# A change to a kernel

A Trainium2 kernel in raw Bass. Each change is traced through the code before it is run; then its result is given, and at the end why.

## The inputs

From the reference program:

~~~python
kernel_name = 'mk_flamingo_gated_d1_seqx_r2_9f6bb4'
~~~

The reference program's inputs, by name, type and shape:

~~~text
x: float32 [2, 2048, 512]
ctx_1024: float32 [2, 154, 512]
g_xattn: float32 [1]
g_ffn: float32 [1]
L0_xattn_wq: float32 [512, 1024]
L0_xattn_wk: float32 [512, 1024]
L0_xattn_wv: float32 [512, 1024]
L0_xattn_wo: float32 [1024, 512]
L0_xattn_bo: float32 [512]
L0_xattn_w1: float32 [512, 2048]
L0_xattn_b1: float32 [2048]
L0_xattn_w2: float32 [2048, 512]
L0_xattn_b2: float32 [512]
L0_xattn_ln1_g: float32 [512]
L0_xattn_ln1_b: float32 [512]
L0_xattn_ln2_g: float32 [512]
L0_xattn_ln2_b: float32 [512]
L0_ffn_Wg: float32 [8, 512]
L0_ffn_W1: float32 [8, 512, 2048]
L0_ffn_b1: float32 [8, 2048]
L0_ffn_W2: float32 [8, 2048, 512]
L0_ffn_b2: float32 [8, 512]
~~~

## The kernel

This version passes the check below. Parts that the changes do not touch are left out, as marked.

~~~python
from contextlib import ExitStack
import concourse.bass as bass
from concourse import mybir
F32 = mybir.dt.float32
F16 = mybir.dt.float16
I32 = mybir.dt.int32
U32 = mybir.dt.uint32
ALU = mybir.AluOpType
ACT = mybir.ActivationFunctionType
AX = mybir.AxisListType.X
P = 128
RSQRT_MAGIC = 1597463007.0
EPS = 1e-5
L2_FLOOR = 1e-24
WS = 256.0
XS = 64.0
HS = 32.0
QK_BACK = 1.0 / (WS * XS)
Y_BACK = 1.0 / (WS * HS)
RAW_RING = 4
DENSE_RING = 3
MW_RING = 4
class Chain:
    def __init__(self, eng, sem):
        self.eng, self.sem, self.n = eng, sem, 0
    def __call__(self, ins):
        self.n += 1
        ins.then_inc(self.sem, 1)
    def wait(self):
        if self.n:
            self.eng.wait_ge(self.sem, self.n)
    def reset(self):
        self.wait()
        if self.n:
            self.eng.sem_clear(self.sem)
        self.n = 0
DENSE = 8
SLOTS = 32
HALVES = 6
HALF_DENSE = 4
ITEMS = [(0, (0,)), (1, (0,)), (2, (0,)), (2, (1,)), (0, (1,)), (1, (1,))] + [(e, (0, 1)) for e in range(3, 8)]
PHASES = DENSE + len(ITEMS)
GROUPS = 8
STEPS = 8
AUX = {"A", "B", "C", "D", "E", "F", "G", "L", "pt", "k", "tt", "cp", "M"}
AUX_ACT = {"A", "B", "C", "D", "E", "G"}
START = (0, 6, 11, 16)
ROUTE = (11, 17, 22, 28)
FRONT = ("m0 m1 D0 E0 A1 N2 W0 W1 W2 W3 B1 W4 W5 W6 W7 C1 r0 r1 F0 D1 E1 A2 N3 u0 f0 Q2 B2 C2 F1 G0 D2 E2 A3 m2 f1 Q3 B3 C3 F2 G1 "
# ... lines 50 to 58 left out
        elif e[0] in "ru":
# ... lines 60 to 63 left out
def turn_tiles(i):
    return [2 * (i % 2), 2 * (i % 2) + 1] if i < HALVES else [0, 1, 2, 3]
# ... lines 66 to 73 left out
    def load(e, m, g, slot, *used):
        nonlocal ring
        order.append((e, m, ring))
        at.setdefault((g, slot), []).append(len(order) - 1)
        ring += 1
        for i in used:
            use[DENSE + i, m] = len(order) - 1
# ... lines 81 to 93 left out
def group_order(g):
    return [4, 5, 6, 7, 0, 1, 2, 3] if g == DENSE + 3 else list(range(GROUPS))
def phase_events(g):
    at = [[] for _ in range(SLOTS)]
    def put(p, *events):
        at[p] += events
    def lists(e, b, p):
        for n in range(4):
            put(p + n, ("O", e, b, n))
        put(p + 6, ("M", e, b))
# ... lines 104 to 208 left out
CONV, CONV_AT, CONV_USE = conversions()
def build(nc, t):
    x_d, ctx_d = t["x"], t["ctx_1024"]
    B, S, D = x_d.shape
    CTX = ctx_d.shape[1]
    INNER = t["L0_xattn_wq"].shape[1]
    MLP = t["L0_xattn_w1"].shape[1]
    E = t["L0_ffn_Wg"].shape[0]
    K = D // P
    CT = INNER // P
    FT = MLP // P
    HD = 64
    NT = B * S // P
    TB = S // P
    CHUNKS = NT // 4
    HALF = CHUNKS // 2
    TOPK = 256
    REST = CTX - P
# ... lines 227 to 229 left out
    z_rows = [nc.dram_tensor(f"z_scratch{b}", (S, 2 * D), F16, kind="Internal").ap() for b in range(B)]
    wp_rows = nc.dram_tensor("wp_scratch", (P, 8192), F16, kind="Internal").ap()
    W1_d, W2_d = t["L0_ffn_W1"], t["L0_ffn_W2"]
    PRO = prologue_schedule()
    PLAN = [phase_events(g) for g in range(PHASES)]
    def walk():
        for g in range(PHASES):
            for p in range(SLOTS):
                yield from PLAN[g][p]
    AUX_ORDER = [e for e in PRO if e[0] in AUX] + [e for e in walk() if e[0] in AUX]
    U = {e: n for n, e in enumerate(AUX_ORDER)}
    A = {e: n for n, e in enumerate(e for e in AUX_ORDER if e[0] in AUX_ACT)}
    PRO_BANK = {"A": ("ph", 0), "G": ("ph", 0), "F": ("ph", 1), "B": ("pa", 0), "C": ("pa", 1), "D": ("py", 2), "E": ("py", 3)}
    LISTS = [e for e in walk() if e[0] == "M"]
    LIST_AT = {e[1:]: n for n, e in enumerate(LISTS)}
# ... lines 245 to 247 left out
    def batches(g):
        return (0, 1) if g < DENSE else ITEMS[g - DENSE][1]
    def tokens(g):
        return 4 * P if len(batches(g)) == 2 else 2 * P
    def x_half(g):
        if g < DENSE:
            return g % 2, 0
        i = g - DENSE
        return (i // 2 % 2, 2 * P * (i % 2)) if i < HALVES else ((i + 1) % 2, 0)
    def y_banks(g):
        return [0, 1, 2, 3] if tokens(g) == 4 * P else turn_tiles(g - DENSE)
# ... lines 259 to 271 left out
    def staging(i):
        return (i // 2 % 2, i % 2) if i < HALVES else ((i + 1) % 2, None)
    PRE = [sum(len(turn_tiles(k)) for k in range(i)) for i in range(len(ITEMS) + 1)]
    RING_END = {}
# ... lines 276 to 280 left out
    with ExitStack() as ctx:
        def sb(name, shape, dt=F32):
            return ctx.enter_context(nc.sbuf_tensor("sb_" + name, shape, dt))
        def sem(name):
            return ctx.enter_context(nc.semaphore(name))
        WQP = sb("wq_wp0", [P, 4 * 4096], F16)
# ... lines 287 to 289 left out
        def cols(ap, at, n, k):
            return ap[:, at:at + n].rearrange("p (k n) -> p k n", k=k)
# ... lines 292 to 301 left out
        ARENA = sb("arena", [P, 4 * 2048])
# ... lines 303 to 308 left out
        QX = sb("qb_xh", [P, 3 * D])
        qb = QX[:, 0:2 * D].rearrange("p (h n) -> p h n", h=2)
        xh = QX[:, 2 * D:3 * D]
        xs = W2[:, 3 * 4096:4 * 4096].bitcast(F32).rearrange("p (j n) -> p j n", j=4)
        xn = sb("xn", [P, D])
        xT = sb("xT", [P, 2, K, P], F16)
        sq = sb("sq", [P, D])
        QREG = sb("qreg", [P, 2048])
# ... lines 317 to 319 left out
        HREG = sb("hreg", [P, 2048])
# ... lines 321 to 325 left out
        def two(c, j):
            return j % 2 if c == CHUNKS - 1 else 0
        def z_slot(c, j):
            return (z[:, 0, :], sq[:, :])[two(c, j)]
        def z_parts(c, j):
            return (z[:, 1, :], xn[:, :])[two(c, j)].bitcast(F16)
        def zT_slot(c, j):
            turned = zT[:, :, :].rearrange("p k n -> p (k n)").bitcast(F16).rearrange("p (h k n) -> p h k n", h=2, k=K)
            return (turned, xT[:, :, :, :])[two(c, j)]
        def z_turn(c, j):
            return 16 * (2 * c + j // 2 + 1)
# ... lines 337 to 346 left out
        PV = sb("wg_vals", [P, D])
# ... lines 348 to 382 left out
        trash = [PV[:, :].bitcast(mybir.dt.uint8), QX[:, 1024:1536].bitcast(mybir.dt.uint8)]
        x_parts = WP1[:, 4096:5120]
        q_parts = WP1[:, 5120:7168]
        n_parts = WP1[:, 7168:8192]
        onehot = QREG[:, :].bitcast(F16).rearrange("p (i n) -> p i n", i=TB)
        zg = xin[:, :, :].rearrange("p j n -> p (j n)").bitcast(F16).rearrange("p (j n) -> p j n", j=4)
        mraw = [WP1[:, i * 4096:(i + 1) * 4096].bitcast(F32) for i in range(2)]
        mw = [WQP[:, i * 4096:(i + 1) * 4096] for i in range(MW_RING)]
        def prob_of(b):
            return prob[:, b * TB:(b + 1) * TB, :]
        def out_tiles(i):
            a, h = staging(i)
            return [acc[a][:, n if h is None else 2 * h + n, :] for n in range(len(turn_tiles(i)))]
        py = ctx.enter_context(nc.psum_tensor("py", [P, 4, 512], F32))
        ph = ctx.enter_context(nc.psum_tensor("ph", [P, 2, 512], F32))
        pa = ctx.enter_context(nc.psum_tensor("pa", [P, 2, 512], F32))
        def bank_for(e):
            if e in PRO:
                name, q = PRO_BANK[e[0]]
                return {"ph": ph, "pa": pa, "py": py}[name][:, q, :]
            return pa[:, U[e] % 2, :]
# ... lines 404 to 432 left out
        xn_norm = sem("xn_normed")
# ... lines 434 to 438 left out
        sq_used = sem("sq_used")
        x_hi, x_lo, s_xT = sem("x_high"), sem("x_split"), sem("x_turned")
        q_hi, q_lo, s_qT = sem("q_high"), sem("q_split"), sem("q_turned")
        n_hi, n_lo, s_nT = sem("xn_high"), sem("xn_split"), sem("xn_turned")
        z_hi, z_lo = sem("z_high"), sem("z_split")
        s_zT = [sem(f"z_turned{j}") for j in range(2)]
        s_tT = [sem(f"token_turned{q}") for q in range(4)]
# ... lines 446 to 456 left out
        dve = sem("dve_chain")
# ... lines 458 to 478 left out
        def rows_of(w, k):
            return w[k * P:(k + 1) * P, :]
# ... lines 481 to 484 left out
        KV_PIECES, Q_PIECES = 2 * K, 3 * K
        def raw_view(i):
            return raw[i % RAW_RING]
# ... lines 488 to 492 left out
        def dense_view(i):
            r = draw[i % DENSE_RING]
            return r.rearrange("p (k n) -> p k n", k=K) if i % 2 == 0 else r
        def conv_up(n):
            e, m, r = CONV[n]
            if r is None:
                return [w1[i][:, :, m * 2 * P:(m + 1) * 2 * P] for i in range(2)]
            return [mw[r % MW_RING][:, i * 1024:(i + 1) * 1024].rearrange("p (k n) -> p k n", k=K) for i in range(2)]
        def conv_down(n):
            e, m, r = CONV[n]
            if r is None:
                return [w2[i][:, 2 * m:2 * m + 2, :] for i in range(2)]
            return [mw[r % MW_RING][:, 2048 + i * 1024:3072 + i * 1024].rearrange("p (f n) -> p f n", f=2) for i in range(2)]
        def raw_up(n):
            return mraw[n % 2][:, 0:1024].rearrange("p (k n) -> p k n", k=K)
        def raw_down(n):
            return mraw[n % 2][:, 1024:2048].rearrange("p (f n) -> p f n", f=2)
        def kv_list():
            out = []
            for name, *i in PRO:
                i = i[-1]
                if name == "c":
                    out += [(name, 0), (name, 1), (name, 2)]
                if name in ("K", "V"):
                    out += [(name, i, 0), (name, i, 1)]
                elif name in ("t", "m", "W"):
                    out.append((name, i))
            return out
        KV = {e: n for n, e in enumerate(kv_list())}
        def kv_at(e):
            return KV[e] % 4 if e[0] not in ("m", "W") else KV[e] % (4 if e[0] == "W" and e[1] >= 10 else 2)
# ... lines 524 to 532 left out
        KV_ACT = {e: n for n, e in enumerate(e for e in kv_list() if e[0] in ("t", "K", "W"))}
        def row0(c, j):
            return c * (4 * P) + j * P
        def b1m_of(e, f):
            return b1m[:, e * FT + f:e * FT + f + 1]
        def f_of(g, s):
            return 2 * group_order(g)[s // 2] + s % 2
        block = ctx.enter_context(nc.Block())
        @block.sync
        def _(sp):
            def load_piece(i):
                if i >= RAW_RING:
                    sp.wait_ge(raw_lo, i - RAW_RING + 1)
                sp.dma_start(raw_view(i), pieces[i][0]).then_inc(s_raw[i % RAW_RING], 16)
            def load_x(c, j):
                if c:
                    sp.wait_ge(x_used, 4 * c + j - 3)
                sp.dma_start(xin[:, j, :], x_rows[row0(c, j):row0(c, j) + P, :]).then_inc(s_x[j], 16)
            def load_dense(i):
                if i < DENSE_RING:
                    sp.wait_ge(kv_done, KV["t", i] + 1)
                else:
                    sp.wait_ge(dn_lo, i - DENSE_RING + 1)
                sp.dma_start(dense_view(i), dense[i][0]).then_inc(s_dn[i % DENSE_RING], 16)
# ... lines 557 to 605 left out
            def store_xa(c):
                for j in range(4):
                    sp.wait_ge(y_evac, EVAC[c, j])
                    sp.dma_start(out_rows[row0(c, j):row0(c, j) + P, :], acc[c % 2][:, j, :]).then_inc(s_out[c % 2][j], 16)
            def store_z(c, j):
                sp.wait_ge(z_lo, 4 * c + j + 1)
                at = row0(c % HALF, j)
                sp.dma_start(z_rows[c // HALF][at:at + P, :], z_parts(c, j)).then_inc(s_zst[j % 2], 16)
            def turn_z(c, j):
                if c == CHUNKS - 1 and j == 1:
                    sp.wait_ge(pe_aux, U["C", c, 3] + 1)
                elif c == CHUNKS - 1 and j > 1:
                    sp.wait_ge(pe_aux, U["L", c, j - 2] + 1)
                elif c or j:
                    n = 4 * c + j - 1
                    sp.wait_ge(pe_aux, U["L", n // 4, n % 4] + 1)
                sp.dma_start_transpose(out=zT_slot(c, j).rearrange("p h k n -> p (h k) n"),
                                       in_=z_parts(c, j)).then_inc(s_zT[j % 2], 16)
            def load_b2(i):
                if i >= 2:
                    sp.wait_ge(pre_done, PRE[i - 1])
                else:
                    sp.wait_ge(xh_ready, 4 * CHUNKS)
                e = ITEMS[i][0]
                sp.dma_start(mb2[i % 2], t["L0_ffn_b2"][e:e + 1, :].broadcast_to([P, D])).then_inc(s_mb2[i % 2], 16)
            def turn_x(c, j):
                n, before = 4 * (c - 1) + j, 4 * c + j - 1
                sp.wait_ge(x_lo, n + 1)
                sp.wait_ge(pe_aux, U["C", before // 4, before % 4] + 1)
                sp.dma_start_transpose(out=xT[:, :, :, :].rearrange("p h k n -> p (h k) n"), in_=x_parts).then_inc(s_xT, 16)
            def turn_q(c, j):
                n, before = 4 * (c - 1) + j, 4 * c + j - 1
                sp.wait_ge(q_lo, n + 1)
                sp.wait_ge(pe_aux, U["F", before // 4, before % 4] + 1)
                sp.dma_start_transpose(out=qT[:, :, :, :].rearrange("p h c n -> p (h c) n"), in_=q_parts).then_inc(s_qT, 16)
            def both_parts(buf):
                return ARENA[:, buf * 4096 + 2048:buf * 4096 + 4096].bitcast(F16).rearrange("p (k n) -> p k n", k=2 * K)
            def turn_xn(c, j):
                sp.wait_ge(n_lo, 4 * (c - 1) + j + 1)
                if c >= 2:
                    sp.wait_ge(h_ready, FT * (c - 1))
                sp.dma_start_transpose(out=both_parts(c % 2)[:, :, j * P:(j + 1) * P], in_=n_parts).then_inc(s_nT, 16)
            def turn_tokens(i, q):
                buf, at = x_half(DENSE + i)
                at += P * turn_tiles(i).index(q)
                sp.wait_ge(s_g[q], GATHERED[i, q])
                readers = [g for g in range(DENSE + i) if x_half(g)[0] == buf and 0 <= at - x_half(g)[1] < tokens(g)]
                sp.wait_ge(h_ready, FT * (readers[-1] + 1))
                sp.dma_start_transpose(out=both_parts(buf)[:, :, at:at + P], in_=zg[:, q, :]).then_inc(s_tT[q], 16)
# ... lines 655 to 692 left out
        def _(pool):
# ... lines 694 to 707 left out
            pool.iota(bits[:, 3:4], pattern=[[0, 1]], base=0, channel_multiplier=1,
                      allow_small_or_imprecise_dtypes=True).then_inc(s_pool0, 1)
            pool.iota(xh[:, 0:P].bitcast(I32), pattern=[[1, P]], base=P, channel_multiplier=-1,
                      allow_small_or_imprecise_dtypes=True).then_inc(s_pool0, 1)
            for i in (2, 3):
# ... lines 713 to 719 left out
            def norm_affine(c, j):
                pool.wait_ge(normed, 4 * c + j + 1)
                ch(pool.tensor_tensor(xh, xh, g1r, ALU.mult))
                ch.wait()
                pool.tensor_tensor(xh, xh, b1r, ALU.add).then_inc(xh_ready, 1)
            def add_bo(c, j):
                pool.wait_ge(q_made, 4 * c + j + 1)
                pool.tensor_tensor(qb[:, j % 2, :], qb[:, j % 2, :], bor, ALU.add).then_inc(qb_ready, 1)
            def x1_affine(c, j):
                a = acc[c % 2][:, j, :]
                pool.wait_ge(x_used, 4 * c + j + 1)
                pool.tensor_tensor(a, a, tb2r, ALU.add).then_inc(acc_ready, 1)
                pool.wait_ge(xn_norm, 4 * c + j + 1)
                ch(pool.tensor_tensor(xn[:, :], xn[:, :], g2r, ALU.mult))
                ch.wait()
                pool.tensor_tensor(xn[:, :], xn[:, :], b2r, ALU.add).then_inc(xn_ready, 1)
            def widen(b):
                pool.wait_ge(tk_prob, b + 1)
                if b:
                    pool.wait_ge(xn_ready, 4 * CHUNKS)
                else:
                    pool.wait_ge(s_wst, 16)
                for n in range(4):
                    pool.tensor_copy(rep[b][:, 512 * n:512 * n + 512].rearrange("p (t c e) -> p t c e", t=4, c=P // E),
                                     prob_of(b)[:, 4 * n:4 * n + 4, :].unsqueeze(2).broadcast_to([P, 4, P // E, E])
                                     ).then_inc(tk_wide, 1)
            def gather(i):
                e, of = ITEMS[i]
                pool.wait_ge(tk_ids, max(LIST_AT[e, b] for b in of) + 1)
                for s in range(2):
                    pool.wait_ge(s_zst[s], 32 * (HALF if of == (0,) else CHUNKS))
                for n, q in enumerate(turn_tiles(i)):
                    if i < 2:
                        pool.wait_ge(x_used, 4 * CHUNKS)
                    else:
                        before = max(k for k in range(i) if q in turn_tiles(k))
                        pool.wait_ge(s_tT[q], GATHERED[before, q])
                    at = 2 * of[0] + n
                    pool.indirect_dma_start(
                        out=zg[:, q, :], out_offset=None, in_=z_rows[at // 2][:, :],
                        in_offset=bass.IndirectOffsetOnAxis(ap=ids[:, e, at:at + 1], axis=0),
                        bounds_check=S - 1, oob_is_err=False).then_inc(s_g[q], 16)
            def scatter(i):
                e, of = ITEMS[i]
                if i == 0:
                    for j in range(4):
                        for k in range(2):
                            pool.wait_ge(s_out[k][j], 16 * HALF)
                for q in range(4):
                    if SCATTERED[i][q]:
                        pool.wait_ge(s_sc[q], 16 * SCATTERED[i][q])
                for n, (q, y) in enumerate(zip(turn_tiles(i), out_tiles(i))):
                    at = 2 * of[0] + n
                    pool.wait_ge(y_evac, EVAC[DENSE + i, y_banks(DENSE + i)[n]])
                    pool.indirect_dma_start(
                        out=out_rows[:, :], out_offset=bass.IndirectOffsetOnAxis(ap=rows_out[:, e, at:at + 1], axis=0),
                        in_=y, in_offset=None, bounds_check=B * S - 1, oob_is_err=True,
                        compute_op=ALU.add).then_inc(s_sc[q], 16)
            def gated_bias(i):
                a, h = staging(i)
                pool.wait_ge(s_mb2[i % 2], 16 * (i // 2 + 1))
                if i < 4 and h == 0:
                    for k in range(4):
                        pool.wait_ge(s_out[a][k], 16 * HALF)
                elif i >= 4:
                    for k in range(4):
                        pool.wait_ge(s_sc[k], 16 * SCATTERED[i - 1][k])
                e, of = ITEMS[i]
                pool.wait_ge(tk_ids, max(LIST_AT[e, b] for b in of) + 1)
                for n, y in enumerate(out_tiles(i)):
                    at = 2 * of[0] + n
                    pool.tensor_tensor(y, mb2[i % 2], gsb[:, e, at:at + 1].broadcast_to([P, D]), ALU.mult).then_inc(pre_done, 1)
            def event(name, *i):
                if name == "N":
                    norm_affine(*i)
                elif name == "pre":
                    gated_bias(*i)
                elif name == "Q":
                    add_bo(*i)
                elif name == ("F" if i[0] else "f"):
                    x1_affine(*i)
                elif name == "gather":
                    gather(*i)
                elif name == "px":
                    widen(*i)
            pool.wait_ge(s_crow, 2)
            norm_affine(0, 0)
            add_bo(0, 0)
            pool.wait_ge(pe_kv, KV["V", 2, 1] + 1)
            pool.memset(mT[:, :, :, :].rearrange("p b c n -> p (b c n)"), 0.0).then_inc(s_mz, 1)
            for e in PRO:
                if e[0] in ("N", "Q", "f") and e not in (("N", 0, 0), ("Q", 0, 0)):
                    event(*e)
            norm_affine(1, 0)
            add_bo(1, 0)
            for g in range(PHASES):
                for p in range(SLOTS):
                    for e in PLAN[g][p]:
                        event(*e)
                if g >= DENSE:
                    scatter(g - DENSE)
                ch.reset()
        @block.scalar
        def _(act):
            def piece_hi(i):
                act.wait_ge(s_raw[i % RAW_RING], 16 * (i // RAW_RING + 1))
                dst = pieces[i][1][0]
                act.activation(dst, raw_view(i), ACT.Copy, scale=WS).then_inc(raw_hi, 1)
            def dense_hi(i):
                act.wait_ge(s_dn[i % DENSE_RING], 16 * (i // DENSE_RING + 1))
                act.activation(dense[i][1][0], dense_view(i), ACT.Copy, scale=WS).then_inc(dn_hi, 1)
            def kv_piece(name, i):
# ... lines 832 to 836 left out
                elif name == "K":
                    for h in range(2):
                        act.wait_ge(pe_kv, KV[name, i, h] + 1)
                        if i or h:
                            act.wait_ge(kv_sq, 2 * i + h)
                        act.activation(xn[:, :], py[:, KV[name, i, h] % 4, :], ACT.Square).then_inc(act_kv, 1)
                elif name == "W":
                    act.wait_ge(pe_kv, KV[name, i] + 1)
                    act.activation(wp[i // CT][0][:, i % CT, :], py[:, kv_at((name, i)), :], ACT.Copy,
                                   scale=WS).then_inc(act_kv, 1)
            def aux_hi(e, dst, scale=1.0):
                src = bank_for(e)
                act.wait_ge(pe_aux, U[e] + 1)
                if len(dst.shape) == 3:
                    src = src.rearrange("p (k n) -> p k n", k=dst.shape[1])
                act.activation(dst, src, ACT.Copy, scale=scale).then_inc(act_aux, 1)
            def square(e, n):
                act.wait_ge(pe_aux, U[e] + 1)
                if n:
                    act.wait_ge(sq_used, n)
                act.activation(sq[:, :], bank_for(e), ACT.Square).then_inc(act_aux, 1)
            def event(e):
# ... lines 859 to 868 left out
                elif name == "a":
                    n = 4 * i[0] + i[1] - 4
                    act.wait_ge(xh_ready, n + 5)
                    act.wait_ge(s_xT if n else s_wst, 16 * max(n, 1))
                    act.activation(x_parts[:, 0:D], xh, ACT.Copy).then_inc(x_hi, 1)
                elif name == "d":
                    n = 4 * i[0] + i[1] - 4
# ... lines 876 to 878 left out
                elif name == "g":
                    n = 4 * i[0] + i[1] - 4
                    act.wait_ge(xn_ready, n + 5)
                    act.wait_ge(s_nT if n else s_wst, 16 * max(n, 1))
                    act.activation(n_parts[:, 0:D], xn[:, :], ACT.Copy).then_inc(n_hi, 1)
                elif name == "Z":
                    c, j = i
                    act.wait_ge(z_ready, 4 * c + j + 1)
                    if c == CHUNKS - 1 and j == 1:
                        act.wait_ge(n_lo, 4 * (CHUNKS - 1))
                    elif c or j:
                        n = 4 * c + j - (2 if c == CHUNKS - 1 and j > 1 else 1)
                        act.wait_ge(s_zst[n % 2], z_turn(n // 4, n % 4))
                        act.wait_ge(s_zT[n % 2], z_turn(n // 4, n % 4))
                    act.activation(z_parts(c, j)[:, 0:D], z_slot(c, j), ACT.Copy).then_inc(z_hi, 1)
                elif name == "ex":
                    act.wait_ge(tk_sub, i[0] + 1)
# ... lines 896 to 955 left out
        def _(v):
            ch = Chain(v, dve)
            TT, TS, STT = v.tensor_tensor, v.tensor_scalar, v.scalar_tensor_tensor
            def rsqrt(n, out):
                a, y, w = (nwt[:, i, 0:n] for i in range(3))
                ch.wait()
                ch(TS(y.bitcast(I32), a.bitcast(I32), -0.5, RSQRT_MAGIC, ALU.mult, ALU.add))
                for k in range(3):
                    ch.wait()
                    ch(TT(w, y, y, ALU.mult))
                    ch.wait()
                    ch(STT(w, w, -0.5, a, ALU.mult, ALU.mult))
                    ch.wait()
                    ch(STT(out if k == 2 else y, w, 1.5, y, ALU.add, ALU.mult))
                ch.wait()
            def piece_lo(i):
                v.wait_ge(raw_hi, i + 1)
                hi, lo = pieces[i][1]
                STT(lo, raw_view(i), WS, hi, ALU.mult, ALU.subtract).then_inc(raw_lo, 1)
            def dense_lo(i):
                v.wait_ge(dn_hi, i + 1)
                hi, lo = dense[i][1]
                STT(lo, dense_view(i), WS, hi, ALU.mult, ALU.subtract).then_inc(dn_lo, 1)
            def bank(src, like):
                return src.rearrange("p (k n) -> p k n", k=like.shape[1]) if len(like.shape) == 3 else src
            def aux_lo(e, hi, lo, scale=None):
                src = bank_for(e)
                v.wait_ge(act_aux, A[e] + 1)
                if scale is None:
                    TT(lo, bank(src, lo), hi, ALU.subtract).then_inc(aux_done, 1)
                else:
                    STT(lo, bank(src, lo), scale, hi, ALU.mult, ALU.subtract).then_inc(aux_done, 1)
            def sum_squares(e, h):
                v.wait_ge(act_aux, A[e] + 1)
                v.tensor_reduce(nwt[:, 0, 8 * h:8 * h + 8], sq[:, :].rearrange("p (h d) -> p h d", d=HD),
                                AX, ALU.add).then_inc(sq_used, 1)
            def normalise_heads(sums, n_sq, src, dst, scale, free):
                v.wait_ge(sums, n_sq)
                ch(TS(nwt[:, 0, :], nwt[:, 0, :], scale, L2_FLOOR * WS * XS * WS * XS * scale, ALU.mult, ALU.max))
                rsqrt(16, nwt[:, 1, :])
                for h in range(2):
                    TT(dst[h].rearrange("p (h d) -> p h d", d=HD),
                       src[h].rearrange("p (h d) -> p h d", d=HD),
                       nwt[:, 1, 8 * h:8 * h + 8].unsqueeze(2).broadcast_to([P, 8, HD]),
                       ALU.mult).then_inc(free, 1)
            def row_stats(c, j):
                if c == 1:
                    v.wait_ge(s_xs, 16)
                else:
                    v.wait_ge(s_x[j], (c + 1) * 16)
                ch(v.bn_stats(st[:, j, :], (xs if c == 1 else xin)[:, j, :]))
            def x_stats():
                ch.wait()
                for j in range(4):
                    ch(v.bn_aggr(mv[:, j, :], st[:, j, :]))
                ch.wait()
                ch(TS(nwt[:, 0, 0:4], mv[:, :, 1], EPS, None, ALU.add))
                rsqrt(4, stat[:, 1, :])
            def norm_stats():
                ch(TT(stat[:, 5, :], stat[:, 1, :], stat[:, 1, :], ALU.mult))
                ch.wait()
                ch(TT(stat[:, 5, :], stat[:, 5, :], mv[:, :, 1], ALU.mult))
                ch.wait()
                ch(TS(nwt[:, 0, 0:4], stat[:, 5, :], EPS, None, ALU.add))
                rsqrt(4, stat[:, 6, :])
                ch(STT(stat[:, 2, :], stat[:, 1, :], XS, stat[:, 6, :], ALU.mult, ALU.mult))
                ch.wait()
            def pair_stats(h):
                a, b = 2 * h, 2 * h + 2
                ch.wait()
                ch(TS(nwt[:, 0, 0:2], mv[:, a:b, 1], EPS, None, ALU.add))
                rsqrt(2, stat[:, 1, a:b])
                ch(TT(stat[:, 5, a:b], stat[:, 1, a:b], stat[:, 1, a:b], ALU.mult))
                ch.wait()
                ch(TT(stat[:, 5, a:b], stat[:, 5, a:b], mv[:, a:b, 1], ALU.mult))
                ch.wait()
                ch(TS(nwt[:, 0, 0:2], stat[:, 5, a:b], EPS, None, ALU.add))
                rsqrt(2, stat[:, 6, a:b])
                ch(STT(stat[:, 2, a:b], stat[:, 1, a:b], XS, stat[:, 6, a:b], ALU.mult, ALU.mult))
                ch.wait()
            def make_q(c, j):
                if j >= 2:
                    v.wait_ge(xn_norm, 4 * c + j - 1)
                TS(qb[:, j % 2, :], xin[:, j, :], mv[:, j, 0:1], stat[:, 1, j:j + 1], ALU.subtract,
                   ALU.mult).then_inc(q_made, 1)
            def norm_x(c, j):
                v.wait_ge(s_x[j], 16 * (c + 1))
                TS(xh, xin[:, j, :], mv[:, j, 0:1], stat[:, 2, j:j + 1], ALU.subtract,
                   ALU.mult).then_inc(normed, 1)
            def add_attention(e):
                _, c, j = e
                x1, a = qb[:, j % 2, :], acc[c % 2][:, j, :]
                v.wait_ge(pe_aux, U[e] + 1)
                v.wait_ge(qb_ready, 4 * c + j + 1)
                STT(x1, bank_for(e), QK_BACK, x1, ALU.mult, ALU.add).then_inc(aux_done, 1)
                v.wait_ge(aux_done, U[e] + 1)
                if c >= 2:
                    v.wait_ge(s_out[c % 2][j], 16 * (c // 2))
                STT(a, x1, gate[:, 2:3], xin[:, j, :], ALU.mult, ALU.add).then_inc(x_used, 1)
            def norm_attention(c, j):
                x1 = qb[:, j % 2, :]
                ch(v.bn_stats(st2[:, :], x1))
                ch.wait()
                ch(v.bn_aggr(mv2[:, :], st2[:, :]))
                ch.wait()
                a, y, w, a2 = nwt[:, 0, 0:1], nwt[:, 1, 0:1], nwt[:, 2, 0:1], nwt[:, 2, 1:2]
                ch(TS(a, mv2[:, 1:2], EPS, 1.0 / (XS * XS), ALU.add, ALU.mult))
                ch(TS(a2, mv2[:, 1:2], EPS, -0.5 / (XS * XS), ALU.add, ALU.mult))
                ch.wait()
                ch(TS(y.bitcast(I32), a.bitcast(I32), -0.5, RSQRT_MAGIC, ALU.mult, ALU.add))
                for k in range(3):
                    ch.wait()
                    ch(TS(w, y, a2, y, ALU.mult, ALU.mult))
                    ch.wait()
                    ch(TS(stat[:, 7, 0:1] if k == 2 else y, w, 1.5, y, ALU.add, ALU.mult))
                ch.wait()
                TS(xn[:, :], x1, mv2[:, 0:1], stat[:, 7, 0:1], ALU.subtract, ALU.mult).then_inc(xn_norm, 1)
            def x_part(c, j):
                n = 4 * (c - 1) + j
                v.wait_ge(x_hi, n + 1)
                TT(x_parts[:, D:2 * D], xh, x_parts[:, 0:D], ALU.subtract).then_inc(x_lo, 1)
            def q_part(c, j):
                n = 4 * (c - 1) + j
                v.wait_ge(q_hi, n + 1)
                TT(q_parts[:, INNER:2 * INNER], QREG[:, 0:INNER], q_parts[:, 0:INNER], ALU.subtract).then_inc(q_lo, 1)
            def xn_part(c, j):
                n = 4 * (c - 1) + j
                v.wait_ge(n_hi, n + 1)
                TT(n_parts[:, D:2 * D], xn[:, :], n_parts[:, 0:D], ALU.subtract).then_inc(n_lo, 1)
            def z_part(c, j):
                v.wait_ge(z_hi, 4 * c + j + 1)
                TT(z_parts(c, j)[:, D:2 * D], z_slot(c, j), z_parts(c, j)[:, 0:D], ALU.subtract).then_inc(z_lo, 1)
            def y_stats(c, j):
                v.wait_ge(y_evac, EVAC[c, j])
                ch(v.bn_stats(st[:, j, :], acc[c % 2][:, j, :]))
                ch.wait()
                ch(v.bn_aggr(mv3[:, j, :], st[:, j, :]))
            def y_deviations():
                ch.wait()
                ch(TS(nwt[:, 0, 0:4], mv3[:, :, 1], EPS, 1.0 / (XS * XS), ALU.add, ALU.mult))
                rsqrt(4, stat[:, 4, :])
            def make_z(c, j):
                if c == CHUNKS - 1 and j > 1:
                    v.wait_ge(z_lo, 4 * c + j - 1)
                elif (c or j) and not (c == CHUNKS - 1 and j == 1):
                    v.wait_ge(z_lo, 4 * c + j)
                TS(z_slot(c, j), acc[c % 2][:, j, :], mv3[:, j, 0:1], stat[:, 4, j:j + 1],
                   ALU.subtract, ALU.mult).then_inc(z_ready, 1)
            def shifted(b):
                n = U["L", HALF * b + HALF - 1, 3]
                v.wait_ge(aux_done, n + 1)
                lg = logit[:, b * TB:(b + 1) * TB, :]
                ch(v.tensor_reduce(smx[:, 0, :], lg, AX, ALU.max))
                ch.wait()
                TT(prob_of(b), lg, smx[:, 0, :].unsqueeze(2).broadcast_to([P, TB, E]),
                   ALU.subtract).then_inc(tk_sub, 1)
            def softmax(b):
                v.wait_ge(tk_exp, b + 1)
                ch(v.tensor_reduce(smx[:, 1, :], prob_of(b), AX, ALU.add))
                ch.wait()
                ch(v.reciprocal(smx[:, 0, :], smx[:, 1, :]))
                ch.wait()
                TT(prob_of(b), prob_of(b), smx[:, 0, :].unsqueeze(2).broadcast_to([P, TB, E]),
                   ALU.mult).then_inc(tk_prob, 1)
            T, cand, taken = (bits[:, i:i + 1] for i in range(3))
            def shift_of(k):
                return 4 * (STEPS - 1 - k)
            def compare(b, k):
                if k == 0:
                    v.wait_ge(aux_done, U["pt", b, 3] + 1)
                ch.wait()
                ch(TS(trash[b], rep[b], (cand if k else steps[:, 0:1]).bitcast(F32), None,
                      ALU.is_ge, ALU.add, accum_out=count[:, :]))
                ch.wait()
                TS(enough[:, 0:1], count[:, :], float(TOPK), None, ALU.is_ge).then_inc(tk_cnt, 1)
            def start_search(e):
                _, b, n = e
                v.wait_ge(pe_aux, U[e] + 1)
                if n == 0:
                    ch(v.memset(T, 0))
                v.tensor_copy(rep[b][:, 512 * n:512 * n + 512], bank_for(e)).then_inc(aux_done, 1)
            def search_step(e):
                _, b, k = e
                v.wait_ge(pe_aux, U[e] + 1)
                TS(taken, bank_for(e)[:, 0:1], -1.0, float(1 << shift_of(k)), ALU.add, ALU.mult).then_inc(aux_done, 1)
                v.wait_ge(aux_done, U[e] + 1)
                ch.wait()
                ch(TT(T, T, taken, ALU.bitwise_or))
                ch.wait()
                if k + 1 < STEPS:
                    ch(TT(cand, T, steps[:, k + 1:k + 2], ALU.bitwise_or))
            def by_tile(a):
                return a.rearrange("p (t e) -> p t e", t=TB)
            def mark(e):
# ... lines 1150 to 1152 left out
                T3 = by_tile(bank_for(e)[:, 0:P])
                TT(by_tile(masks[:, 0, :]), prob_of(b), T3, ALU.is_gt)
                TT(by_tile(masks[:, 1, :]), prob_of(b), T3, ALU.is_equal).then_inc(aux_done, 1)
                ch(v.tensor_copy(by_tile(vals[:, cs, 0]), tile_id[:, :].unsqueeze(2).broadcast_to([P, TB, E])))
                ch(TS(ps, prob_of(b).rearrange("p t e -> p (t e)"), 2.0 ** 14, None, ALU.mult))
                ch.wait()
                ch(v.tensor_copy(vals[:, cs, 1], ps))
                ch.wait()
                ch(TT(vals[:, cs, 2], ps, vals[:, cs, 1], ALU.subtract))
            def positions(e):
                b = e[1]
# ... lines 1164 to 1170 left out
                need3 = need[:, :].unsqueeze(1).broadcast_to([P, TB, E])
                ch(TT(by_tile(eqs), by_tile(pre[:, 1, :]), need3, ALU.is_lt))
                ch(TT(by_tile(pos[:, cs]), by_tile(pre[:, 1, :]), need3, ALU.min))
                ch.wait()
                ch(TT(eqs, eqs, masks[:, 1, :], ALU.mult))
                ch(TT(pos[:, cs], pos[:, cs], pre[:, 0, :], ALU.add))
                ch.wait()
                ch(TT(sel, eqs, masks[:, 0, :], ALU.add))
                ch.wait()
                ch(STT(pos[:, cs], pos[:, cs], 1.0, sel, ALU.add, ALU.mult))
# ... lines 1181 to 1183 left out
            def one_hots(e, b, n4):
                at = LIST_AT[e, b]
                if n4 == 0 and at:
                    v.wait_ge(pe_aux, U[LISTS[at - 1]] + 1)
                for n in range(4 * n4, 4 * n4 + 4):
                    c = (b * TB + n) * E + e
                    o = TS(onehot[:, n, :], iota16[:, :], pos[:, c:c + 1], None, ALU.is_equal)
                o.then_inc(tk_oh, 1)
            def lists_out(ev):
                _, e, b = ev
                v.wait_ge(pe_aux, U[ev] + 1)
                src = bank_for(ev)[:, 0:6].rearrange("p (h v) -> p h v", v=3)
                ch(v.tensor_copy(ids[:, e, 2 * b:2 * b + 2], src[:, :, 0]))
                ch(TS(rows_out[:, e, 2 * b:2 * b + 2], src[:, :, 0], float(b * S), None, ALU.add))
                v.tensor_copy(lists[:, :, :], src[:, :, 1:3]).then_inc(aux_done, 1)
                v.wait_ge(aux_done, U[ev] + 1)
                o = gs[:, e, 2 * b:2 * b + 2]
                ch(TT(o, lists[:, :, 0], lists[:, :, 1], ALU.add))
                ch.wait()
                ch(TS(o, o, 2.0 ** -14, gate[:, 5:6], ALU.mult, ALU.mult))
                ch.wait()
                TS(gsb[:, e, 2 * b:2 * b + 2], o, 1.0 / Y_BACK, None, ALU.mult).then_inc(tk_ids, 1)
            def event(e):
# ... lines 1207 to 1239 left out
                elif name == "G":
                    aux_lo(e, *(xnT[i[0] % 2][k][:, :, i[1] * P:(i[1] + 1) * P] for k in range(2)))
                elif name == "Y":
                    y_stats(*i)
                elif name == "y":
                    y_deviations()
                elif name == "Z":
                    make_z(*i)
                elif name == "L":
                    v.wait_ge(pe_aux, U[e] + 1)
                    v.tensor_reduce(logit[:, 4 * i[0] + i[1], :], bank_for(e)[:, 0:2 * E].rearrange("p (h e) -> p e h", h=2),
                                    AX, ALU.add).then_inc(aux_done, 1)
                elif name == "s1":
                    shifted(*i)
                elif name == "s2":
                    softmax(*i)
                elif name == "pt":
                    start_search(e)
                elif name == "kc":
                    compare(*i)
                elif name == "k":
                    search_step(e)
                elif name == "th":
                    v.tensor_copy(thrT, T.bitcast(F32).broadcast_to([P, P])).then_inc(tk_thr, 1)
                elif name == "tt":
                    mark(e)
                elif name == "cp":
                    positions(e)
                elif name == "O":
                    one_hots(*i)
                elif name == "M":
                    lists_out(e)
                elif name == "a":
                    x_part(*i)
                elif name == "d":
                    q_part(*i)
                elif name == "g":
                    xn_part(*i)
                elif name == "e":
                    z_part(*i)
                elif name == "v":
                    group_lo(*i)
            def split_hidden(g, s):
                n, i, N = g * FT + s, s % 2, tokens(g)
                v.wait_ge(h_high, n + 1)
                STT(hT[:, i, 1, 0:N], gf[:, i, 0:N], HS, hT[:, i, 0, 0:N], ALU.mult, ALU.subtract).then_inc(h_split, 1)
            def group_lo(n):
                v.wait_ge(mw_hi, 2 * n + 1)
                hi, lo = conv_up(n)
                STT(lo, raw_up(n), WS, hi, ALU.mult, ALU.subtract).then_inc(mw_lo, 1)
                v.wait_ge(mw_hi, 2 * n + 2)
                hi, lo = conv_down(n)
                STT(lo, raw_down(n), WS, hi, ALU.mult, ALU.subtract).then_inc(mw_lo, 1)
            def dense_out(c):
                v.wait_ge(s2_done, c * FT + FT)
                v.wait_ge(acc_ready, c * 4 + 4)
                for j in range(4):
                    STT(acc[c % 2][:, j, :], py[:, j, :], gate[:, 4:5], acc[c % 2][:, j, :],
                        ALU.mult, ALU.add).then_inc(y_evac, 1)
            def item_out(i):
                g = DENSE + i
                e, of = ITEMS[i]
                last = i == len(ITEMS) - 1
                for n, (q, y) in enumerate(zip(y_banks(g), out_tiles(i))):
                    at = 2 * of[0] + n
                    v.wait_ge(s2_done, g * FT + (FT - 1 + n if last else FT))
                    v.wait_ge(pre_done, PRE[i] + n + 1)
                    STT(y, py[:, q, :], gs[:, e, at:at + 1], y, ALU.mult, ALU.add).then_inc(y_evac, 1)
            v.wait_ge(s_ln1, 32)
            TS(b1r, b1r, XS, None, ALU.mult).then_inc(s_crow, 1)
            v.wait_ge(s_ctx, 64)
            for i in range(3):
# ... lines 1312 to 1318 left out
            for i in range(3):
                TS(ctx_t[i], ctx_t[i], mv[:, i, 0:1], stat[:, 0, i:i + 1], ALU.subtract, ALU.mult).then_inc(ctx_norm, 1)
            def constants():
                v.wait_ge(s_tanh, 1)
# ... lines 1323 to 1334 left out
                ch.wait()
                STT(wgT[:, :, E:2 * E], src, WS, wgT[:, :, 0:E], ALU.mult, ALU.subtract).then_inc(kv_done, 1)
                mod = xh[:, 0:P].bitcast(I32)
                v.wait_ge(s_pool0, 5)
                ch(TS(mod, mod, E - 1, None, ALU.bitwise_and))
# ... lines 1340 to 1348 left out
            def kv_piece(name, i):
                def bank_of(*e):
                    return py[:, kv_at(e), :]
                if name == "t":
                    v.wait_ge(act_kv, KV_ACT[name, i] + 1)
                    hi, lo = (knT[:, h, :, i * P:(i + 1) * P] for h in range(2))
                    TT(lo, bank_of("t", i).rearrange("p (k n) -> p k n", k=K), hi,
                       ALU.subtract).then_inc(kv_done, 1)
                elif name == "K":
                    for h in range(2):
                        v.wait_ge(act_kv, KV_ACT[name, i, h] + 1)
                        v.tensor_reduce(nwt[:, 0, 8 * h:8 * h + 8], xn[:, :].rearrange("p (h d) -> p h d", d=HD),
                                        AX, ALU.add).then_inc(kv_sq, 1)
                    normalise_heads(kv_sq, 2 * i + 2, [bank_of("K", i, h) for h in range(2)],
# ... lines 1363 to 1382 left out
                elif name == "W":
                    v.wait_ge(act_kv, KV_ACT[name, i] + 1)
                    hi, lo = (wp[i // CT][h][:, i % CT, :] for h in range(2))
                    STT(lo, bank_of("W", i), WS, hi, ALU.mult, ALU.subtract).then_inc(kv_done, 1)
            for e in PRO:
                if e[0] == "P":
# ... lines 1389 to 1428 left out
        def _(pe):
            mm, tr = pe.matmul, pe.transpose
            PASSES = ((0, 0), (0, 1), (1, 0))
            def free_bank(e):
                if U[e] >= 2:
                    pe.wait_ge(aux_done, U[e] - 1)
            def transposes(src, out):
                for k in range(K):
                    n = tr(out[:, k * P:(k + 1) * P], src[:, k * P:(k + 1) * P], ident[:, :])
                n.then_inc(pe_aux, 1)
            def split_product(out, lhs, rhs, n):
                for k in range(n):
                    for i, (a, b) in enumerate(PASSES):
                        x = mm(out, lhs(a, k), rhs(b, k), start=(k == 0 and i == 0), stop=(k == n - 1 and i == 2))
                return x
# ... lines 1444 to 1475 left out
            def last_down(g):
                banks, early, late = y_banks(g), FT - 2, FT - 1
                for f, j in ((early, 0), (early, 1), (early, 2), (late, 0), (late, 1), (late, 2), (early, 3), (late, 3)):
                    if j == 0:
                        pe.wait_ge(h_split, g * FT + f + 1)
                    w = conv_down(CONV_USE[g, group_order(g)[f // 2]])
                    for i, (a, b) in enumerate(PASSES):
                        x = mm(py[:, banks[j], :], hT[:, f % 2, a, j * P:(j + 1) * P], w[b][:, f % 2, :],
                               start=False, stop=(f == late and i == 2))
                    if f == late:
                        x.then_inc(s2_done, 1)
            def event(e):
# ... lines 1488 to 1495 left out
                if name == "A":
                    pe.wait_ge(xh_ready, 4 * i[0] + i[1] + 1)
                    transposes(xh, out)
                elif name in ("B", "C"):
                    h = int(name == "C")
# ... lines 1501 to 1517 left out
                elif name == "G":
                    pe.wait_ge(xn_ready, 4 * i[0] + i[1] + 1)
                    transposes(xn, out)
                elif name == "L":
                    c, j = i
# ... lines 1523 to 1545 left out
            def ranks(out, mk):
                mt = mk.rearrange("p g (t e) -> p g t e", t=TB)
                for n in range(TB):
                    mm(out[:, 256:256 + E], ones16[:, :], mt[:, 0, n, :], start=(n == 0), stop=(n == TB - 1))
                mm(out[:, 0:256], below16[:, :], mk.rearrange("p g c -> p (g c)"), start=True, stop=False,
                   skip_group_check=True)
                pre4 = out[:, 0:256].rearrange("p (g t e) -> p g t e", g=2, t=TB)
                for n in range(TB - 1):
                    x = mm(pre4[:, :, n + 1:TB, :], ones16[:, :],
                           mt[:, :, n:n + 1, :].broadcast_to([P, 2, TB - 1 - n, E]),
                           start=False, stop=(n == TB - 2), skip_group_check=True)
                x.then_inc(pe_aux, 1)
            def one_list(ev, out):
                _, e, b = ev
                pe.wait_ge(tk_oh, 4 * LIST_AT[e, b] + 4)
                for h in range(2):
                    for n in range(TB):
                        x = mm(out[:, 3 * h:3 * h + 3], onehot[:, n, h * P:(h + 1) * P],
                               vals[:, (b * TB + n) * E + e, :], start=(n == 0), stop=(n == TB - 1))
                x.then_inc(pe_aux, 1)
            pe.wait_ge(s_pool0, 3)
            def after_user(e):
                if e in KV:
                    pe.wait_ge(kv_done, KV[e] + 1)
                elif e:
                    pe.wait_ge(aux_done, U[e] + 1)
            def kv_bank(*e):
                after_user(BEFORE[e])
                return py[:, kv_at(e), :]
# ... lines 1575 to 1645 left out
_INS = ["x", "ctx_1024", "g_xattn", "g_ffn", "L0_xattn_wq", "L0_xattn_wk", "L0_xattn_wv", "L0_xattn_wo",
# ... lines 1647 to 1649 left out
def kernel(**inputs):
# ... lines 1651 to 1656 left out
    for name in _INS:
        a = _np.ascontiguousarray(inputs[name])
        arrays[f"in_{name}_dram"] = a
        tensors[name] = nc.dram_tensor(f"in_{name}_dram", a.shape, _mybir.dt.from_np(a.dtype),
                                       kind="ExternalInput").ap()
    tensors["out"] = nc.dram_tensor("out_0_dram", (2, 2048, 512), _mybir.dt.float32, kind="ExternalOutput").ap()
# ... lines 1663 to 1666 left out
~~~

## The check

Each version is built for the chip and then run in the instruction-level simulator with its race detector on. The run must end, and the outputs must be finite and agree with the reference within bounds. A version can fail by a data race, a semaphore race, a deadlock, NaN or inf, wrong values, a read of memory that it has not written, or a refusal by the build. The simulator fills memory that was never written with NaN and refuses most reads of bytes that still belong to an earlier tile.

## Change 1, to the kernel above

~~~diff
--- before.py
+++ after.py
@@ -775,6 +775,17 @@
                         out=out_rows[:, :], out_offset=bass.IndirectOffsetOnAxis(ap=rows_out[:, e, at:at + 1], axis=0),
                         in_=y, in_offset=None, bounds_check=B * S - 1, oob_is_err=True,
                         compute_op=ALU.add).then_inc(s_sc[q], 16)
+            def x_part(c, j):
+                n = 4 * (c - 1) + j
+                pool.wait_ge(x_hi, n + 1)
+                pool.tensor_tensor(x_parts[:, D:2 * D], xh, x_parts[:, 0:D], ALU.subtract).then_inc(x_lo, 1)
+            def xn_part(c, j):
+                n = 4 * (c - 1) + j
+                pool.wait_ge(n_hi, n + 1)
+                pool.tensor_tensor(n_parts[:, D:2 * D], xn[:, :], n_parts[:, 0:D], ALU.subtract).then_inc(n_lo, 1)
+            def z_part(c, j):
+                pool.wait_ge(z_hi, 4 * c + j + 1)
+                pool.tensor_tensor(z_parts(c, j)[:, D:2 * D], z_slot(c, j), z_parts(c, j)[:, 0:D], ALU.subtract).then_inc(z_lo, 1)
             def gated_bias(i):
                 a, h = staging(i)
                 pool.wait_ge(s_mb2[i % 2], 16 * (i // 2 + 1))
@@ -794,6 +805,12 @@
                     norm_affine(*i)
                 elif name == "pre":
                     gated_bias(*i)
+                elif name == "a":
+                    x_part(*i)
+                elif name == "g":
+                    xn_part(*i)
+                elif name == "e":
+                    z_part(*i)
                 elif name == "Q":
                     add_bo(*i)
                 elif name == ("F" if i[0] else "f"):
@@ -1070,21 +1087,10 @@
                     ch(TS(stat[:, 7, 0:1] if k == 2 else y, w, 1.5, y, ALU.add, ALU.mult))
                 ch.wait()
                 TS(xn[:, :], x1, mv2[:, 0:1], stat[:, 7, 0:1], ALU.subtract, ALU.mult).then_inc(xn_norm, 1)
-            def x_part(c, j):
-                n = 4 * (c - 1) + j
-                v.wait_ge(x_hi, n + 1)
-                TT(x_parts[:, D:2 * D], xh, x_parts[:, 0:D], ALU.subtract).then_inc(x_lo, 1)
             def q_part(c, j):
                 n = 4 * (c - 1) + j
                 v.wait_ge(q_hi, n + 1)
                 TT(q_parts[:, INNER:2 * INNER], QREG[:, 0:INNER], q_parts[:, 0:INNER], ALU.subtract).then_inc(q_lo, 1)
-            def xn_part(c, j):
-                n = 4 * (c - 1) + j
-                v.wait_ge(n_hi, n + 1)
-                TT(n_parts[:, D:2 * D], xn[:, :], n_parts[:, 0:D], ALU.subtract).then_inc(n_lo, 1)
-            def z_part(c, j):
-                v.wait_ge(z_hi, 4 * c + j + 1)
-                TT(z_parts(c, j)[:, D:2 * D], z_slot(c, j), z_parts(c, j)[:, 0:D], ALU.subtract).then_inc(z_lo, 1)
             def y_stats(c, j):
                 v.wait_ge(y_evac, EVAC[c, j])
                 ch(v.bn_stats(st[:, j, :], acc[c % 2][:, j, :]))
@@ -1269,14 +1275,8 @@
                     one_hots(*i)
                 elif name == "M":
                     lists_out(e)
-                elif name == "a":
-                    x_part(*i)
                 elif name == "d":
                     q_part(*i)
-                elif name == "g":
-                    xn_part(*i)
-                elif name == "e":
-                    z_part(*i)
                 elif name == "v":
                     group_lo(*i)
             def split_hidden(g, s):
~~~

### Trace

1. Hunks in order.
 - Pool gains `x_part`, `xn_part`, `z_part`: they read `xh`, `xn`, `z_slot` and the high halves, write the low halves, and increment `x_lo`, `n_lo`, `z_lo`.
 - Pool's `event` dispatches "a", "g", "e" to them.
 - The Vector queue loses the three functions, with their waits on `x_hi`, `n_hi`, `z_hi`.
 - Vector's `event` loses the three branches; "d" (`q_part`) stays.

2. Operands. `x_parts`, `n_parts` and `z_parts` are SBUF (WP1, z, xn); `xh` lies in QX. For chunk 7 odd j, z_slot is `sq` and z_parts is `xn` as F16. No PSUM operand reaches Pool. Subtract with fp32 in and fp16 out is the same elementwise form. Names `x_parts`, `n_parts`, `x_hi`, `n_hi`, `z_hi` are visible to the Pool closure. No buffer grows.

3. Count of events. Do any "a", "g", "e" fall in the prologue, where Pool filters to `("N", "Q", "f")`? The indices are n = 4*(c-1)+j, so "a" and "g" start at chunk 1; the printed part of FRONT has none of the three. Pool walks every PLAN[g][p], as the phases require. The prologue schedule is partly left out, but the printed range gives one increment per event. Each of x_lo, n_lo, z_lo has one incrementing engine, and nothing clears them: `ch.reset()` clears only Pool's chain semaphore.

4. Read after write on Pool. `norm_affine(1,0)` writes xh and raises xh_ready to 5. ACT "a" with n=0 waits `xh_ready` ≥ 5, copies, increments x_hi to 1. Pool `x_part(1,0)` waits x_hi ≥ 1. That closes the read of xh through ACT, and the same chain closes xn through xn_ready and n_hi. The Skill's warning about different Q7 cores does not bite, since partitions coincide and the wait is present.

5. z. Can Vector overwrite z_slot while Pool reads it? `make_z(c, j)` for (0,1) waits z_lo ≥ 1; for (3,2) waits z_lo ≥ 14; for (7,1) it uses `sq` and skips the wait; for (7,2) it waits z_lo ≥ 29, the part of (7,0); for (7,3), z_lo ≥ 30, the part of (7,1). Those waits name the completion of z_part, so z_slot is covered on Pool too. The parts buffer is covered by ACT's s_zst and s_zT waits, which follow from z_lo through SP.

6. xh, written next by Vector. `norm_x(c, j)` prints `v.wait_ge(s_x[j], 16 * (c + 1))` and then `TS(xh, xin[:, j, :], ...)`. s_x says that the input row block arrived; it says nothing about readers of xh. Before the change, Vector itself ran `v.wait_ge(x_hi, n + 1)` and read xh in x_part(1,0), then norm_x(1,1) behind it on its queue. That wait covered ACT's read of xh, and the low half's read was Vector's own. Both are now gone from Vector.

7. x_lo → turn_x → s_xT → PE → pe_aux → ACT → act_aux → Vector `sum_squares` would order it only if Vector handles B or C of (1,0) before making xh for (1,1). `turn_x(1,1)` waits for C(1,0), but that holds SP, not norm_x. In the prologue string N2 follows A1 directly, ahead of B1; with the same shape in later chunks the replaced "a" was the only thing between consecutive uses of xh. The order in phase_events, and Vector's event branch for N, are partly left out, so an x_lo wait there cannot be excluded; none is printed in norm_x.

8. xn, the same question. `norm_attention(c, j)` writes `xn[:, :]` after only chain waits. For (1,1), add_attention before it waits pe_aux for F and `qb_ready` ≥ 6. Q(1,1) needs no xn_norm wait in make_q (j < 2), so Pool's add_bo for it can precede xn_part(1,0). Neither names n_lo. Removed from Vector was `v.wait_ge(n_hi, n + 1)`, which protected ACT's read, plus the read itself in queue order. `turn_xn` waits n_lo on SP, and its transposed data is used by a later phase's up products, so that path returns too late. At the chunk end, ACT's Z(7,1) does wait `n_lo` ≥ 28, which covers that one reuse of xn.

9. Pool progress. x_part waits ACT, ACT waits an earlier s_xT, SP waits an earlier C and x_lo. All point backwards in index; a later Pool event is not needed in printed lines. widen and gather come after chunk 7's routing inputs. No cycle is shown. The added waits do delay Pool, which widens the window in which Vector can run ahead.

10. Weighing. z is closed by make_z's z_lo waits. xh and xn keep writers on Vector while both remaining readers (ACT and Pool) are on other queues, and the waits that tied them left with the moved functions. The forecast is a data race on xh at chunk 1, then on xn. The residual doubt is a wait in the unseen Vector event lines or an ordering by the plan.

Verdict before the run: it fails with a data race (chance of passing: 30 in 100).

### Result

The version failed with a data race.

~~~text
RaceCondition: Single-core race (core 0)
WRITE(sb_xn) without proper synchronization with prior op READ(sb_xn) which is Pool instruction #63, but this WRITE is only synchronized with Pool instructions through #61.
Prior Instruction I-1122 :  PL TensorTensor wait:S[xn_high]>=1 out=[dt.float16@sb_wp1_set+7680:[[8192, 128], [1, 512]]] in=[dt.float32@sb_xn_set:[[512, 128], [1, 512]], dt.float16@sb_wp1_set+7168:[[8192, 128], [1, 512]]] op=AluOpType.subtract  update:S[xn_split]++1
Current Instruction I-5896 : DVE TensorScalarPtr wait:S[dve_chain]>=71 out=[dt.float32@sb_xn_set:[[512, 128], [1, 512]]] in=[dt.float32@sb_qb_xh_set+512:[[1536, 128], [1, 512]], dt.float32@sb_mv2_set:[[2, 128], [1, 1]], dt.float32@sb_stat_set+28:[[32, 128], [1, 1]]] op0=AluOpType.subtract reverse0=False op1=AluOpType.mult reverse1=False apply_transpose=False is_tensor_scalar_addr=False is_scalar_tensor_tensor=False is_tensor_tensor_scan=False negate_second_output=False  update:S[xn_normed]++1
~~~

## Trying a fix

Step 8 found it. Pool instruction #63, waiting `xn_high` ≥ 1, is `xn_part(1, 0)`; Vector's write of `sb_xn` is `norm_attention(1, 1)`, synchronized with Pool only through #61. It needs the preceding `n_lo` count; `norm_x` prints no wait on `x_lo` either, and gets one.

~~~diff
--- before.py
+++ after.py
@@ -1057,4 +1057,6 @@
                    ALU.mult).then_inc(q_made, 1)
             def norm_x(c, j):
+                if 4 * (c - 1) + j > 0:
+                    v.wait_ge(x_lo, 4 * (c - 1) + j)
                 v.wait_ge(s_x[j], 16 * (c + 1))
                 TS(xh, xin[:, j, :], mv[:, j, 0:1], stat[:, 2, j:j + 1], ALU.subtract,
@@ -1087,4 +1089,6 @@
                     ch(TS(stat[:, 7, 0:1] if k == 2 else y, w, 1.5, y, ALU.add, ALU.mult))
                 ch.wait()
+                if 4 * (c - 1) + j > 0:
+                    v.wait_ge(n_lo, 4 * (c - 1) + j)
                 TS(xn[:, :], x1, mv2[:, 0:1], stat[:, 7, 0:1], ALU.subtract, ALU.mult).then_inc(xn_norm, 1)
             def q_part(c, j):
~~~

For part n the new waits need n completed low halves, so the immediately preceding part has been read by Pool and, through its high-half wait, by ACT. The guard omits chunk 0 and (1, 0). A deadlock would need a plan that places a part after the next row's write, which the old Vector order makes unlikely. A second race through aliased `z` or `WP1` memory in left-out lines remains the main risk. Chance of passing: 82 in 100.

The patched version passed the check.

The pass confirms that with both waits the check finds no race, deadlock or wrong value; the patched version was not run on a chip. The patch cures the `xn` fault. The `x_lo` wait was not tested alone, so its need is not proven. Pool keeps all three moved subtracts, but Vector can no longer run ahead of their `xn` reads. The deadlock forecast guessed at the left-out plan.

## Why change 1 failed

The deciding rule is from the Trainium skill's architecture page: engines run in parallel, order between them comes only from semaphores, and unsynced access to the same memory is a real hazard. Before the change, Vector's `n_hi` wait covered ScalarE's read, and the chain waits in `norm_attention` covered the subtract's own read before the next write. A chip could therefore compute a low half from the next tile's `xn` (not run).

The trace in hindsight. The forecast of a data race was right, and step 8 decided it. Step 10 ranks "a data race on xh at chunk 1, then on xn"; the reported pair is on `sb_xn`, and no `xh` pair is named. Step 7's claim that "a" was "the only thing between consecutive uses of xh" rests on the left-out `phase_events`, so it was a guess. Whether `xh` raced stays open; the patched version has the `x_lo` wait there. For `xn`, the message settles step 10's doubt that an unseen wait or the plan might order the pair. Step 9's "widen and gather come after chunk 7's routing inputs" is too broad: `widen(0)` waits only for `tk_prob` >= 1 and `s_wst`, and `shifted(0)` takes its logits up to L of (3,3). The verdict does not rest on it.

To carry over. To carry over, in full: when a read of a reused buffer moves to another engine, check that the buffer's next write is ordered after that read's completion, by its own wait or through a chain of waits, since a wait that moves with the instruction no longer holds the old engine, and that engine's own chain waits do not cover a read on another queue.
